# A change to a kernel

A Trainium2 kernel in raw Bass. Each change is traced through the code before it is run; then its result is given, and at the end why.

## The inputs

From the reference program:

~~~python
kernel_name = 'mk_prb_d2_jaxref_r8_7fa0b8'
~~~

The reference program's inputs, by name, type and shape:

~~~text
L0_attn_x: float32 [8, 512, 128]
L0_attn_Wk: float32 [128, 128]
L0_attn_Wq: float32 [128, 128]
L0_attn_Wv: float32 [128, 128]
L0_attn_Wo: float32 [128, 128]
L0_attn_bo: float32 [128]
L0_attn_kln_w: float32 [8]
L0_attn_kln_b: float32 [8]
L0_attn_qln_w: float32 [8]
L0_attn_qln_b: float32 [8]
L0_ffn_norm_gamma: float32 [128]
L0_ffn_slot_norm_gamma: float32 [128]
L0_ffn_slot_embeds: float32 [8, 64, 128]
L0_ffn_w1: float32 [8, 128, 512]
L0_ffn_b1: float32 [8, 512]
L0_ffn_w2: float32 [8, 512, 128]
L0_ffn_b2: float32 [8, 128]
L1_attn_w_q12: float32 [128, 256]
L1_attn_w_k12: float32 [128, 256]
L1_attn_w_v: float32 [128, 128]
L1_attn_lambda_q1: float32 [128]
L1_attn_lambda_k1: float32 [128]
L1_attn_lambda_q2: float32 [128]
L1_attn_lambda_k2: float32 [128]
L1_ffn_ln1_weight: float32 [128]
L1_ffn_ln1_bias: float32 [128]
L1_ffn_ln2_weight: float32 [128]
L1_ffn_ln2_bias: float32 [128]
L1_ffn_qkv_weight: float32 [256, 128]
L1_ffn_proj_weight: float32 [128, 128]
L1_ffn_router_weight: float32 [128, 8]
L1_ffn_moe_w1: float32 [8, 128, 512]
L1_ffn_moe_w2: float32 [8, 512, 128]
~~~

## The kernel

This version passes the check below. Parts that the changes do not touch are left out, as marked.

~~~python
from contextlib import ExitStack
import concourse.bass as bass
from concourse import mybir
ALU = mybir.AluOpType
ACT = mybir.ActivationFunctionType
F32 = mybir.dt.float32
F32R = mybir.dt.float32r
BF16 = mybir.dt.bfloat16
I32 = mybir.dt.int32
X = mybir.AxisListType.X
P = 128
B, T, D = 8, 512, 128
NT = T // P
TILES = B * NT
H, HD = 16, 8
ES, EXP, SLOTS = 512, 8, 64
HID = 512
NJ = HID // P
EPS = 1e-5
NEG = -1.0e30
# ... lines 21 to 27 stand in the diff
class Chain:
    def __init__(self, eng, sem):
        self.eng, self.sem, self.start, self.n, self.it, self.per = eng, sem, 0, 0, 0, 0
    def loop(self, it, per):
        self.start, self.n, self.it, self.per = self.start + self.n, 0, it, per
    def end_loop(self, times):
        assert self.n == self.per, (self.n, self.per)
        self.start, self.n, self.it, self.per = self.start + times * self.per, 0, 0, 0
    def link(self, ins):
        self.n += 1
        ins.then_inc(self.sem, 1)
        self.eng.wait_ge(self.sem, self.it * self.per + (self.start + self.n))
def at(half, par, per, n):
    return half * (2 * per) + (par * per + n)
G = 4
NG = H // G
SL = 32
# ... lines 45 to 72 left out
    def __init__(self, rounds, eng, sem, stream, times=1):
        self.eng, self.sem, self.names, self.times = eng, sem, rounds.streams[stream], times
# ... lines 75 to 93 left out
        for kt in range(NT):
# ... lines 95 to 156 left out
        for c, (turn, hidden, output) in enumerate(((-2.5, 0, 2), (-1.5, 1, 4), (-0.8, 3, 5))):
# ... lines 158 to 164 left out
def build(nc, x_in, wqkv_in, wo_in, bo_in, qlnw_in, qlnb_in, klnw_in, klnb_in, gam_in, sgam_in, slots_in,
          w1_in, b1_in, w2_in, b2_in, wq12_in, wk12_in, wv_in, lams_in,
          lnc_in, wqkv1_in, wproj_in, wr_in, mw1_in, mw2_in, out):
    ctx = ExitStack()
    with ctx:
        def sb(name, shape, dt=F32, at=None):
            return (at or ctx).enter_context(nc.sbuf_tensor(name, shape, dt))
        def sem(name):
            return ctx.enter_context(nc.semaphore(name))
        pair01 = [ctx.enter_context(nc.psum_tensor(f"banks{i}", [P, 2, 512], F32)) for i in range(4)]
        bank = [pair01[i // 2][:, i % 2, :] for i in range(8)]
        banks2 = [pair01[i][:] for i in range(3)]
        x = sb("x", [P, TILES + 2 * NT, D])
        ident = sb("ident", [P, P])
        st = sb("st", [P, TILES + 2 * NT, 2])
        sd = sb("sd", [P, TILES])
        rstd = sb("rstd", [P, TILES])
        bn6 = sb("bn6", [P, 8, 6])
        mv = sb("mv", [P, NT, 2])
        wo = sb("wo", [P, D])
        bo = sb("bo", [P, D])
        eps = sb("eps", [P, 1])
        turns = sem("turns")
        s_x = [sem(f"x_in{c}") for c in range(4)]
        s_w = sem("weights_in")
        s_const = sem("constants_made")
        dve_own, act_own, pool_own = sem("dve_own"), sem("act_own"), sem("pool_own")
        s_var = sem("variance_ready")
        s_sd = sem("deviation_ready")
        s_out = sem("out_written")
        memQ = ctx.enter_context(ExitStack())
        qkv = sb("qkv", [P, TILES, 3 * D], at=memQ)
# ... lines 197 to 241 stand in the diff
        xc = C("xc", [P, NT, D])
        gam, sgam = C("gam", [P, D]), C("sgam", [P, D])
        se, sn = C("se", [P, 4, D]), C("sn", [P, 4, D])
        sns = C("sns", [P, 4, 3])
        snT = C("snT", [P, ES])
        xf = C("xf", [P, TILES + 2 * NT])
        xfa = C("xfa", [P, 3, TILES])
# ... lines 249 to 256 left out
        b1, b2 = C("b1", [P, EXP * NJ]), C("b2", [P, EXP])
        hT = C("hT", [P, NJ, 512])
        pair = C("pair", [P, B, P])
# ... lines 260 to 262 left out
        C_in = sem("C_weights_in")
        C_ss, C_sd, C_snp, C_sns = sem("C_sn_sq"), sem("C_sn_sd"), sem("C_snT_psum"), sem("C_snT_sbuf")
        C_sn = sem("C_sn_ready")
        C_xf = sem("C_xf_sd")
# ... lines 267 to 272 left out
        C_hp, C_hs = sem("C_hidden_psum"), sem("C_hidden_sbuf")
        C_ep, C_es = sem("C_expert_psum"), sem("C_expert_sbuf")
        C_pp, C_ps = sem("C_pair_psum"), sem("C_pair_sbuf")
# ... lines 276 to 281 stand in the diff
        Dm = lambda name, shape, dt=F32, at=memD: sb("D_" + name, shape, dt, at=at)
        y = Dm("y", [P, TILES + 2 * NT, D])
        ao = Dm("ao", [P, TILES, D])
# ... lines 285 to 288 left out
        memD1 = ctx.enter_context(ExitStack())
        D1 = lambda name, shape, dt=F32: Dm(name, shape, dt, memD1)
# ... lines 291 to 370 left out
        memF.close()
        memD.close()
        rows_dram = nc.dram_tensor("rows_dram", (EXP * CAP, RW), F32, kind="Internal").ap()
        y_dram = nc.dram_tensor("y_dram", (2 * B * T, D), F32, kind="Internal").ap()
        block = ctx.enter_context(nc.Block())
        @block.sync
        def _(sp):
# ... lines 378 to 389 stand in the diff
                sp.dma_start(w1[:, par, :], w1_in[bass.ds(pr * (2 * P) + par * P, P), :]).then_inc(C_w[par], 16)
                sp.dma_start(w2[:, par, :, :], w2_in[bass.ds(pr * (2 * HID) + par * HID, HID), :].rearrange(
                    "(j p) d -> p j d", p=P)).then_inc(C_w[par], 16)
            expert_weights(0, 0)
            expert_weights(0, 1)
            with sp.Fori(0, B // 2) as hb:
                for par in range(2):
                    sp.wait_ge(C_ta, C_ROUNDS.passed("ta", hb, False, "u", par, 3))
                    sp.dma_start(comb_dram[bass.ds(hb * 2 + par, 1)].squeeze(0),
# ... lines 399 to 406 left out
            with sp.Fori(0, B // 2) as hb:
                for par in range(2):
                    sp.wait_ge(C_op, at(hb, par, NT, NT))
                    sp.dma_start(cst[:, par, :, :].rearrange("p m n -> p (m n)"),
                                 comb_dram[bass.ds(hb * 2 + par, 1)].squeeze(0)).then_inc(C_st[par], 16)
            sp.wait_ge(B_const, 1)
            def spread_keys(it, first):
                skips = [Skip(B_ROUNDS, sp, B_kp[g], f"K{g}", 64) for g in range(NG)] if first else None
                for item in B_ROUNDS.streams["misc"]:
# ... lines 416 to 418 left out
                    sp.wait_ge(B_me, B_ROUNDS.passed("misc", it, item in EARLY, kind, g, 0))
                    for r in range(G):
                        rows = slice(SL * r, SL * r + SL)
                        sp.dma_start(kp[rows, g % NG, r, :].bitcast(F32), kt_[rows, g % 2, :].bitcast(F32)
                                     ).then_inc(B_kp[g % NG], 16)
# ... lines 424 to 428 left out
            for g in range(NG):
                sp.wait_ge(B_kp[g], 64 * 2 * (B // 2 + 2))
            sp.sem_inc(B_end, 1)
            sp.wait_ge(B_end, 5)
# ... lines 433 to 437 left out
            for n in range(4):
                sp.dma_start(lam[:, n, :], lams_in[n, :].partition_broadcast(P)).then_inc(D_in, 16)
# ... lines 440 to 485 left out
        def _(pool):
            g = nc.gpsimd
            own = Chain(pool, pool_own)
            g.memset(eps[:], EPS).then_inc(s_const, 1)
# ... lines 490 to 495 stand in the diff
            own.link(g.tensor_copy(identb[:], ident[:]))
            own.link(g.memset(mask_q[:], 0.0))
            own.link(g.memset(mask_k[:], 1.0))
            own.link(g.affine_select(out=mask_q[:], in_=mask_q[:], compare_op=ALU.is_ge, fill=NEG, base=0,
                                     pattern=[[-1, P]], channel_multiplier=1))
            own.link(g.affine_select(out=mask_k[:], in_=mask_k[:], compare_op=ALU.is_ge, fill=0.0, base=0,
                                     pattern=[[1, P]], channel_multiplier=-1))
            g.memset(qs[:].bitcast(F32), 0.0)
            own.link(g.memset(ks[:].bitcast(F32), 0.0))
            own.link(g.memset(vp[:], 0.0))
            g.memset(ks[:].bitcast(F32).rearrange("p a t (h s) -> p (a t h) s", s=SL)[:, :, 3 * HD:3 * HD + 2], 1.0)
            own.link(g.memset(vp[:].rearrange("p a t (h s) -> p (a t h) s", s=SL)[:, :, HD:HD + 1], 1.0))
            g.memset(kp[:].bitcast(F32), 0.0).then_inc(B_const, 1)
            pool.wait_ge(B_in, 16 * 4)
# ... lines 510 to 515 left out
            pool.wait_ge(B_const, 1)
            with pool.Fori(0, B // 2) as hb:
                own.loop(hb, 2 * 8)
                for par in range(2):
                    i0 = hb * (2 * NT) + par * NT
                    g_last = NG * par + NG - 1 - PG
                    for n, padded, ready in ((1, ks, B_ks), (0, qs, B_qs)):
                        pool.wait_ge(B_mf, B_ROUNDS.passed("misc", hb, False, "KZ"[1 - n], g_last, 0))
# ... lines 524 to 540 left out
                        g.tensor_tensor(low, flat, dst[:, :, 0:HD].bitcast(F32), ALU.subtract).then_inc(ready, 1)
                        pool.wait_ge(ready, hb * 2 + (par + 1))
                    pool.wait_ge(B_pv, B_ROUNDS.passed("pv", hb, False, "pv", g_last, NT - 1))
# ... lines 544 to 548 left out
                    ins.then_inc(B_v, 1)
                    xb = x[:, bass.ds(i0, NT), :]
                    pool.wait_ge(C_os, TILES + 4)
                    g.tensor_tensor(xb, xb, bo[:].unsqueeze(1).broadcast_to([P, NT, D]), ALU.add).then_inc(B_bo, 1)
# ... lines 553 to 570 left out
            with pool.Fori(0, NT) as j:
                for par in range(2):
# ... lines 573 to 586 left out
                    g.tensor_tensor(sc[:].rearrange("p n t h -> p n t h"), sc[:],
                                    smx[:].unsqueeze(2).broadcast_to([P, 4, S1, H]), ALU.subtract).then_inc(D_sub, 1)
# ... lines 589 to 604 left out
            own.link(g.affine_select(out=tri[:], in_=tri[:], compare_op=ALU.is_gt, fill=0.0, base=0,
                                     pattern=[[1, P]], channel_multiplier=-1))
# ... lines 607 to 610 left out
            for k in range(2):
                g.iota(ids[:, k, :], pattern=[[P, TILES]], base=k * B * T, channel_multiplier=1).then_inc(F_const, 1)
# ... lines 613 to 642 left out
                                in_=yo[:, par, m, :], in_offset=None, bounds_check=2 * B * T - 1, oob_is_err=False
                            ).then_inc(G_zs[par], 16)
        @block.vector
# ... lines 646 to 708 stand in the diff
                for item in C_ROUNDS.order:
                    kind, b, u = item
                    ahead = item in C_ROUNDS.early
# ... lines 712 to 715 left out
                    if kind == "g":
                        wait(C_sp, "s", "s", b - 2, 0)
                        i0 = (it + ahead) * (2 * NT) + b * NT
                        for t in range(NT):
                            ins = v.tensor_scalar(xc[:, t, :], x[:, bass.ds(i0 + t, 1), :].squeeze(1),
                                                  st[:, bass.ds(i0 + t, 1), 0], xf[:, bass.ds(i0 + t, 1)],
# ... lines 722 to 734 left out
                    elif kind == "u" and u >= 4:
                        wait(C_tp, "turn", "u", b, u)
                        if u == 4:
                            wait(C_sp, "s", "s", b - 1, 0)
                        v.tensor_copy(disp[:, :, (u - 4) * P:(u - 3) * P],
                                      bank[C_TURN_BANKS[C_ROUNDS.streams["turn"].index(item) % 3]][:].rearrange(
                                          "p (t n) -> p t n", t=NT)).then_inc(C_td, 1)
                    if first and kind in skips and not (kind == "u" and u < 4):
                        skips[kind].after(item)
            dve_round_c(-1, True)
            with dve.Fori(0, B // 2) as it:
# ... lines 746 to 751 stand in the diff
            dve.sem_inc(C_pp, 2)
            with dve.Fori(0, EXP // 2) as pr:
                for par in range(2):
                    dve.wait_ge(C_ep, at(pr, par, 1, 1) + 1)
                    if par == 0:
                        dve.wait_ge(C_pp, pr * 2 + 2)
                    v.tensor_scalar(pair[:, :, par * SLOTS:(par + 1) * SLOTS],
                                    bank[4 + par][:].rearrange("p (b s) -> p b s", b=B),
                                    b2[:, bass.ds(pr * 2 + par, 1)], None, ALU.add).then_inc(C_es, 1)
            dve.wait_ge(C_crs, 1)
            with dve.Fori(0, B // 2) as hb:
                for par in range(2):
                    for t in range(NT):
                        i = hb * (2 * NT) + (par * NT + t)
                        xi = x[:, bass.ds(i, 1), :].squeeze(1)
                        dve.wait_ge(C_op, at(hb, par, NT, t + 1) + 2 * NT)
                        v.scalar_tensor_tensor(out=xi, in0=bank[t][:, 0:D], scalar=crs[:, bass.ds(i, 1)], in1=xi,
                                               op0=ALU.mult, op1=ALU.add).then_inc(C_os, 1)
            def dve_round(it, first):
                skips = {"q": Skip(B_ROUNDS, dve, B_mx, "q"), "m": Skip(B_ROUNDS, dve, B_md, "m"), "rows": Skip(B_ROUNDS, dve, B_m, "rows")} if first else None
                def max_q(item):
                    _, g, i = item
                    qt, hp = divmod(i, 2)
                    dve.wait_ge(B_s1, B_ROUNDS.passed("q", it, item in EARLY, "q", g, i))
                    v.tensor_reduce(mneg[:, g % 2, qt, 2 * hp:2 * hp + 2], banks2[pair_of_banks(item)][:, :, 0:(qt + 1) * P],
                                    X, ALU.max, negate=True).then_inc(B_mx, 1)
                def max_rows(item):
                    _, g, i = item
                    dve.wait_ge(B_mx, B_ROUNDS.passed("q", it, item in EARLY, "q", g, i))
                    rows = qs[:, g // NG, :, :].rearrange("p t (h s) -> p t h s", s=SL)[:, :, G * (g % NG):G * (g % NG) + G, :]
                    own.link(v.tensor_copy(rows[:, :, :, 3 * HD], mneg[:, g % 2, :, :]))
                    v.tensor_tensor(rows[:, :, :, 3 * HD + 1], mneg[:, g % 2, :, :],
                                    rows[:, :, :, 3 * HD].bitcast(F32), ALU.subtract).then_inc(B_m, 1)
                def masked(item):
                    _, g, kt = item
                    dve.wait_ge(B_ex, B_ROUNDS.passed("k", it, item in EARLY, "k", g, 2 * kt + 1))
                    w = pt[:, :, PT_AT[kt]:PT_AT[kt] + P]
                    v.scalar_tensor_tensor(out=w, in0=w, scalar=BIG, in1=mask_k[:].unsqueeze(1).broadcast_to([P, G, P]),
                                           op0=ALU.min, op1=ALU.mult).then_inc(B_md, 1)
                def normalise(g):
                    dve.wait_ge(B_mf, B_ROUNDS.passed("misc", it, False, "O", g, 0))
                    o = bank[6][:].rearrange("p (t h s) -> p t h s", t=NT, h=G)
                    own.link(v.reciprocal(orc[:], o[:, :, :, HD]))
                    if g % NG == 0:
                        dve.wait_ge(B_mf, B_ROUNDS.passed("misc", it, False, "A", g - 1, 0))
# ... lines 797 to 800 left out
                    dve.sem_inc(B_me, 1)
                def residual(g):
                    dve.wait_ge(B_mf, B_ROUNDS.passed("misc", it, False, "W", g, 0))
                    dve.wait_ge(B_bo, at(it, g // NG, 1, 1))
                    xb = x[:, bass.ds(it * (2 * NT) + (g // NG) * NT, NT), :].rearrange("p t d -> p (t d)")
                    own.link(v.tensor_tensor(xb, bank[6][:], xb, ALU.add))
                    dve.sem_inc(B_me, 1)
# ... lines 808 to 866 left out
            for n in range(2):
                ins = v.tensor_tensor_reduce(out=lam[:, 2 * n, :], in0=lam[:, 2 * n, :], in1=lam[:, 2 * n + 1, :],
                                             scale=1.0, scalar=0.0, op0=ALU.mult, op1=ALU.add,
                                             accum_out=lms[:, n:n + 1])
# ... lines 871 to 1038 left out
            def dve_round_g(it, first):
                skips = {"t": Skip(G_ROUNDS, dve, G_ts, "t"), "y": Skip(G_ROUNDS, dve, G_ys, "y")} if first else None
                for item in G_ROUNDS.order:
# ... lines 1042 to 1046 left out
                    if kind == "t":
# ... lines 1048 to 1059 left out
                        v.tensor_tensor(xl[:, e, cols], xe_c, xh[:, e, cols].bitcast(F32), ALU.subtract).then_inc(G_ts, 1)
# ... lines 1061 to 1074 left out
            with dve.Fori(0, B // 2) as hb:
                own.loop(hb, 2 * 2)
                for par in range(2):
                    dve.wait_ge(G_bk[par], hb * 32 + 32)
                    for k in range(2):
                        for t in range(NT):
                            i = hb * (2 * NT) + (par * NT + t)
                            xi = x[:, bass.ds(i, 1), :].squeeze(1)
                            ins = v.scalar_tensor_tensor(out=xi, in0=back[:, par, k, t, :], scalar=share[:, k, bass.ds(i, 1)],
                                                         in1=xi, op0=ALU.mult, op1=ALU.add)
                        own.link(ins)
                    dve.sem_inc(G_bu, 1)
                    dve.sem_inc(G_xr, 1)
            own.end_loop(B // 2)
        @block.scalar
# ... lines 1090 to 1119 stand in the diff
                skips = {"l": Skip(C_ROUNDS, act, C_ex, "l"), "s": Skip(C_ROUNDS, act, C_ss2, "s"),
                         "ta": Skip(C_ROUNDS, act, C_ta, "ta")} if first else None
                for item in C_ROUNDS.order:
# ... lines 1123 to 1128 left out
                    if kind in "xu":
                        wait(C_tp, "turn", kind, b, u)
                        src = bank[C_TURN_BANKS[C_ROUNDS.streams["turn"].index(item) % 3]][:]
                        if kind == "x":
                            a.copy(xgT[:, b, :], src).then_inc(C_ta, 1)
# ... lines 1134 to 1138 left out
                    elif kind == "l":
                        wait(C_mx, "l", "l", b, u)
                        wait(C_tp, "turn", "u", b - (u < 4), (u - 4) % 8)
                        acc = csum[:, bass.ds((it + ahead) * (2 * NT) + b * NT + u, 1)] if u < 4 else esum[:, u % 4:u % 4 + 1]
                        a.activation(ec[:, u % 4, :], bank[2 + u % 4][:], ACT.Exp, bias=nmax[:, u % 4:u % 4 + 1],
                                     accum_out=acc).then_inc(C_ex, 1)
                    else:
                        wait(C_sp, "s", "s", b, 0)
                        a.copy(slotsT[:, bass.ds(it * 2 + b, 1), :].squeeze(1), bank[6][:]).then_inc(C_ss2, 1)
                    if first:
                        skips["ta" if kind in "xu" else kind].after(item)
            act_round_c(-1, True)
            with act.Fori(0, B // 2) as it:
                act_round_c(it, False)
            act.sem_inc(C_ep, 1)
            with act.Fori(0, EXP // 2) as pr:
                for par in range(2):
                    act.wait_ge(C_ep, at(pr, par, 1, 1))
                    for j in range(NJ):
                        act.wait_ge(C_hp, at(pr, par, NJ, j + 1))
                        a.activation(hT[:, j, :], bank[j][:], ACT.Gelu,
                                     bias=b1[:, bass.ds(pr * (2 * NJ) + (par * NJ + j), 1)]).then_inc(C_hs, 1)
                for q in range(2):
                    act.wait_ge(C_pp, pr * 2 + (q + 1) + 2)
                    a.copy(eo[:, 4 * q:4 * q + 4, bass.ds(pr, 1), :].squeeze(2),
                           bank[6 + q][:].rearrange("p (b d) -> p b d", b=4)).then_inc(C_ps, 1)
            act.wait_ge(C_ps, 8 + 2)
            for n, w in enumerate((qlnw_in, klnw_in, qlnb_in, klnb_in)):
                act.dma_start(ln8[:, n, :], w.partition_broadcast(P)).then_inc(B_in, 16)
            def act_round(it, first):
                skips = {n: Skip(B_ROUNDS, act, s_, n) for n, s_ in (("k", B_ex), ("ot", B_ot), ("misc", B_me))} if first else None
                def turned(item, dst):
                    kind, g, _ = item
                    act.wait_ge(B_mf, B_ROUNDS.passed("misc", it, item in EARLY, kind, g, 0))
                    if kind == "K":
                        act.wait_ge(B_kp[(g - 2) % NG], 64 * B_ROUNDS.passed(f"K{(g - 2) % NG}", it, item in EARLY, "K", g - 2, 0))
                    a.copy(dst, bank[6][:]).then_inc(B_me, 1)
                def expo(item):
                    _, g, i = item
                    kt, hp = divmod(i, 2)
                    act.wait_ge(B_s2, B_ROUNDS.passed("k", it, item in EARLY, "k", g, i))
                    act.wait_ge(B_pv, B_ROUNDS.passed("pv", it, item in EARLY, "pv", g - 1, kt))
                    w = T - kt * P
                    a.activation(pt[:, 2 * hp:2 * hp + 2, PT_AT[kt]:PT_AT[kt] + w], banks2[pair_of_banks(item)][:, :, 0:w],
                                 ACT.Exp).then_inc(B_ex, 1)
                def out_T(item):
                    _, g, kt = item
                    act.wait_ge(B_pv, B_ROUNDS.passed("pv", it, item in EARLY, "pv", g, kt))
                    a.copy(ot[:, g % 2, :], bank[7][:]).then_inc(B_ot, 1)
# ... lines 1188 to 1207 left out
            act.sem_inc(B_end, 1)
            act.wait_ge(B_end, 5)
            act.wait_ge(D_var, 1)
            a.activation(sd[:], sd[:], ACT.Sqrt, bias=eps[:, 0:1]).then_inc(D_sd, 1)
            act.wait_ge(D_var, 2)
            a.activation(var2[:], var2[:], ACT.Sqrt, bias=eps[:, 0:1]).then_inc(D_sd, 1)
# ... lines 1214 to 1228 left out
            def act_round_d(it, first):
                skips = {"y": Skip(D_ROUNDS, act, D_ys, "y"), "misc": Skip(D_ROUNDS, act, D_me, "misc"),
                         "s": Skip(D_ROUNDS, act, D_ex, "s"), "T": Skip(D_ROUNDS, act, D_te, "T")} if first else None
                for item in D_ROUNDS.order:
# ... lines 1233 to 1246 left out
                    elif kind == "s":
                        wait(D_tf, "T", "T", b - 1, n // 2)
                        wait(D_mx, "s", "s", b, n)
                        a.activation(pr_[:, n, :], bank[2 + n % 4][:], ACT.Exp, bias=dmx[:, n:n + 1],
                                     accum_out=dsum[:, n:n + 1]).then_inc(D_ex, 1)
                    elif kind == "T":
                        wait(D_tf, "T", "T", b, n)
                        wait(D_wf, "w", "w", b - (n < 2), (n - 2) % NT)
                        a.copy(dfT[:, n % 2, :], bank[1][:]).then_inc(D_te, 1)
                    elif kind == "ge":
                        act.wait_ge(D_sub, at(it, b, 1, 1))
                        a.activation(sc[:], sc[:], ACT.Exp, scale=float(HD) ** -0.5).then_inc(D_se, 1)
# ... lines 1259 to 1265 left out
            a.activation(oms[:], oms[:], ACT.Sqrt, bias=eps[:, 0:1]).then_inc(D_rms, 1)
            act.wait_ge(D_rms, 2)
            act.sem_inc(F_aof, 2)
            with act.Fori(0, B // 2) as hb:
                for par in range(2):
                    act.wait_ge(F_aof, at(hb, par, 1, 1))
                    a.copy(aos[:, par], ao[:, bass.ds(hb * (2 * NT) + par * NT, NT), :]).then_inc(F_ao, 1)
                for par in range(2):
                    act.wait_ge(F_aof, at(hb, par, 1, 1) + 2)
                    a.copy(aoT[:, par, :], bank[par][:]).then_inc(F_at, 1)
            act.wait_ge(F_var, 1)
            a.activation(sd[:], sd[:], ACT.Sqrt, bias=eps[:, 0:1]).then_inc(F_sd, 1)
            act.sem_inc(F_rp, 2)
            with act.Fori(0, B // FQ) as hq:
                for q in range(FQ):
# ... lines 1281 to 1285 left out
                    a.copy(xs[:, q, 1, :, 0:D], xs[:, q, 0, :, 0:D]).then_inc(F_x2, 1)
# ... lines 1287 to 1311 left out
                        act.dma_start(back[:, par, k, :, :], y_dram[bass.ds(hb * (2 * T) + (par * T + k * B * T), T), :]
                                      .rearrange("(t p) d -> p t d", p=P)).then_inc(G_bk[par], 16)
        @block.tensor
# ... lines 1315 to 1342 stand in the diff
                for item in C_ROUNDS.order:
                    kind, b, u = item
                    ahead = item in C_ROUNDS.early
# ... lines 1346 to 1349 left out
                    if kind in "xu":
                        before, earlier = C_ROUNDS.place_before("turn", item, 3, first)
# ... lines 1352 to 1368 left out
                    elif kind == "l":
# ... lines 1370 to 1376 left out
                        t_.matmul(bank[2 + u % 4][:], left, right, start=True, stop=True).then_inc(C_lg, 1)
# ... lines 1378 to 1394 left out
            with pe.Fori(0, EXP // 2) as pr:
                for par in range(2):
# ... lines 1397 to 1403 left out
                    for j in range(NJ):
                        pe.wait_ge(C_hs, at(pr, par, NJ, j + 1) + 4)
                        ins = t_.matmul(bank[4 + par][:], w2[:, par, j, :], hT[:, j, :], start=(j == 0),
# ... lines 1407 to 1409 left out
                for bb in range(B):
                    if bb % 4 == 0:
                        pe.wait_ge(C_ps, pr * 2 + (bb // 4 + 1))
                    ins = t_.transpose(bank[6 + bb // 4][:, (bb % 4) * P:(bb % 4 + 1) * P], pair[:, bb, :], ident[:])
                    if bb % 4 == 3:
                        ins.then_inc(C_pp, 1)
            skips = {n: Skip(B_ROUNDS, pe, s_, n) for n, s_ in (("q", B_s1), ("k", B_s2), ("pv", B_pv), ("misc", B_mf))}
            pe.wait_ge(C_ps, 8 + 2)
            pe.sem_inc(C_os, 4)
            with pe.Fori(0, B // 2) as hb:
                for par in range(2):
                    pe.wait_ge(C_st[par], hb * 16 + 16)
                    for t in range(NT):
                        pe.wait_ge(C_os, at(hb, par, NT, t + 1))
                        for m in range(4):
                            ins = t_.matmul(bank[t][:, 0:D], cst[:, par, m, t * P:(t + 1) * P],
                                            eo[:, bass.ds(hb * 2 + par, 1), m, :].squeeze(1), start=(m == 0),
                                            stop=(m == 3))
                        ins.then_inc(C_op, 1)
            def pe_round(it, first):
                def batches(item):
                    return it * 2 + (2 * (item in EARLY) + item[1] // NG + 1)
                def free_banks(item):
                    before, earlier = B_ROUNDS.place_before("unit", item, 3, first)
                    if before:
                        pe.wait_ge(B_mx if before[0] == "q" else B_ex,
                                   B_ROUNDS.value(before[0], it, before, earlier))
                    return pair_of_banks(item)
                def scores_q(item):
# ... lines 1439 to 1441 left out
                    if i == 0:
                        pe.wait_ge(B_me, B_ROUNDS.passed("misc", it, item in EARLY, "Q", g, 0))
                        pe.wait_ge(B_kp[g % NG], 64 * B_ROUNDS.passed(f"K{g % NG}", it, item in EARLY, "K", g, 0))
# ... lines 1445 to 1450 left out
                    ins.then_inc(B_s1, 1)
                def scores_k(item):
                    _, g, i = item
                    kt, hp = divmod(i, 2)
                    ring = free_banks(item)
                    if i == 0:
                        pe.wait_ge(B_me, B_ROUNDS.passed("misc", it, item in EARLY, "Z", g, 0))
# ... lines 1458 to 1461 left out
                    ins.then_inc(B_s2, 1)
                def weigh_values(item):
                    _, g, kt = item
                    pe.wait_ge(B_md, B_ROUNDS.passed("m", it, item in EARLY, "m", g, kt))
                    if kt == 0:
                        if g % NG == 0:
                            pe.wait_ge(B_v, batches(item))
                        pe.wait_ge(B_ot, B_ROUNDS.passed("ot", it, item in EARLY, "pv", g - 1, NT - 1))
# ... lines 1470 to 1474 left out
                    ins.then_inc(B_pv, 1)
# ... lines 1476 to 1728 left out
~~~

## The check

Each version is built for the chip and then run in the instruction-level simulator with its race detector on. The run must end, and the outputs must be finite and agree with the reference within bounds. A version can fail by a data race, a semaphore race, a deadlock, NaN or inf, wrong values, a read of memory that it has not written, or a refusal by the build. The simulator fills memory that was never written with NaN and refuses most reads of bytes that still belong to an earlier tile.

## Change 1, to the kernel above

~~~diff
--- before.py
+++ after.py
@@ -21,7 +21,8 @@
 BIG = 3.0e38
 PT_AT = (0, T, 2 * T - P, 3 * T - 3 * P)
 KV, S1 = 8, 8
-NA = TILES // 2
+CHUNK = 8
+PAIRS = TILES // 2
 A_TURN_BANKS = (0, 1, 6, 7)
 RW = D + 1
 CAP = 1280
@@ -197,45 +198,18 @@
         rst8 = sb("rst8", [P, TILES, 2 * H], at=memQ)
         memA = ctx.enter_context(ExitStack())
         wqkv = sb("wqkv", [P, 3 * D], at=memA)
+        wcen = sb("wcen", [P, 3 * D], at=memA)
         wsum = sb("wsum", [P, 2 * H], at=memA)
-        xnA = sb("xnA", [P, 4, D], at=memA)
-        xTA = sb("xTA", [P, 4, P], at=memA)
+        centre = sb("centre", [P, P], at=memA)
+        xTA = sb("xTA", [P, 4, 2 * P], at=memA)
         sqA = sb("sqA", [P, 4, 2 * D], at=memA)
-        A_wc = sem("A_weights_centred")
-        A_xn = sem("A_xn_ready")
+        A_wc, A_wp, A_ws = sem("A_weights_centred"), sem("A_weights_in_psum"), sem("A_weights_in_sbuf")
+        A_rs = sem("A_rstd_of_chunk")
         A_xTp, A_xTs = sem("A_xT_in_psum"), sem("A_xT_in_sbuf")
         A_qp, A_qs = sem("A_qkv_in_psum"), sem("A_qkv_in_sbuf")
         A_sq, A_ss = sem("A_squares_ready"), sem("A_squares_summed")
-        A_var, A_sd = sem("A_all_summed"), sem("A_deviation_ready")
+        A_sd = sem("A_deviation_ready")
         A_done = sem("A_rstd_ready")
-        memA.close()
-        memB = ctx.enter_context(ExitStack())
-        Bm = lambda name, shape, dt=F32: sb("B_" + name, shape, dt, at=memB)
-        identb = Bm("identb", [P, P], BF16)
-        mask_q, mask_k = Bm("mask_q", [P, P], BF16), Bm("mask_k", [P, P])
-        lnw, lnb = Bm("lnw", [P, 2, D]), Bm("lnb", [P, 2, D])
-        ln8 = Bm("ln8", [P, 4, HD])
-        n1 = Bm("n1", [P, NT, D])
-        qs, ks = Bm("qs", [P, 2, NT, H * SL], F32R), Bm("ks", [P, 2, NT, H * SL], F32R)
-        vp = Bm("vp", [P, 2, NT, H * SL])
-        kp = Bm("kp", [P, NG, G, T], F32R)
-        kt_ = Bm("kt", [P, 2, T], F32R)
-        qt1, qt2 = Bm("qt1", [P, 2, T], F32R), Bm("qt2", [P, 2, T], F32R)
-        mneg = Bm("mneg", [P, 2, NT, G])
-        pt = Bm("pt", [P, G, NT * (NT + 1) // 2 * P])
-        ot = Bm("ot", [P, 2, T])
-        orc = Bm("orc", [P, NT, G])
-        atok = Bm("atok", [P, NT, D])
-        aT = Bm("aT", [P, T])
-        B_in, B_const = sem("B_ln_in"), sem("B_constants")
-        B_ks, B_qs, B_v, B_bo = sem("B_k_split"), sem("B_q_split"), sem("B_v_padded"), sem("B_bo_added")
-        B_mf, B_me = sem("B_misc_full"), sem("B_misc_empty")
-        B_kp = [sem(f"B_kp{i}") for i in range(NG)]
-        B_s1, B_mx, B_m = sem("B_scores_q"), sem("B_max"), sem("B_max_in_q")
-        B_s2, B_ex = sem("B_scores_k"), sem("B_exp")
-        B_md, B_pv, B_ot = sem("B_masked"), sem("B_pv"), sem("B_o_in_sbuf")
-        B_end = sem("B_over")
-        memB.close()
         memC = ctx.enter_context(ExitStack())
         C = lambda name, shape, dt=F32: sb("C_" + name, shape, dt, at=memC)
         ec = C("ec", [P, 4, 512])
@@ -276,6 +250,34 @@
         C_st, C_op, C_os = [sem("C_staged_even"), sem("C_staged_odd")], sem("C_out_psum"), sem("C_out_sbuf")
         C_crs = sem("C_sums_inverted")
         memC.close()
+        memA.close()
+        memB = ctx.enter_context(ExitStack())
+        Bm = lambda name, shape, dt=F32: sb("B_" + name, shape, dt, at=memB)
+        identb = Bm("identb", [P, P], BF16)
+        mask_q, mask_k = Bm("mask_q", [P, P], BF16), Bm("mask_k", [P, P])
+        lnw, lnb = Bm("lnw", [P, 2, D]), Bm("lnb", [P, 2, D])
+        ln8 = Bm("ln8", [P, 4, HD])
+        n1 = Bm("n1", [P, NT, D])
+        qs, ks = Bm("qs", [P, 2, NT, H * SL], F32R), Bm("ks", [P, 2, NT, H * SL], F32R)
+        vp = Bm("vp", [P, 2, NT, H * SL])
+        kp = Bm("kp", [P, NG, G, T], F32R)
+        kt_ = Bm("kt", [P, 2, T], F32R)
+        qt1, qt2 = Bm("qt1", [P, 2, T], F32R), Bm("qt2", [P, 2, T], F32R)
+        mneg = Bm("mneg", [P, 2, NT, G])
+        pt = Bm("pt", [P, G, NT * (NT + 1) // 2 * P])
+        ot = Bm("ot", [P, 2, T])
+        orc = Bm("orc", [P, NT, G])
+        atok = Bm("atok", [P, NT, D])
+        aT = Bm("aT", [P, T])
+        B_in, B_const = sem("B_ln_in"), sem("B_constants")
+        B_ks, B_qs, B_v, B_bo = sem("B_k_split"), sem("B_q_split"), sem("B_v_padded"), sem("B_bo_added")
+        B_mf, B_me = sem("B_misc_full"), sem("B_misc_empty")
+        B_kp = [sem(f"B_kp{i}") for i in range(NG)]
+        B_s1, B_mx, B_m = sem("B_scores_q"), sem("B_max"), sem("B_max_in_q")
+        B_s2, B_ex = sem("B_scores_k"), sem("B_exp")
+        B_md, B_pv, B_ot = sem("B_masked"), sem("B_pv"), sem("B_o_in_sbuf")
+        B_end = sem("B_over")
+        memB.close()
         comb_dram = nc.dram_tensor("comb_dram", (B, P, 4 * T), F32, kind="Internal").ap()
         memQ.close()
         memD = ctx.enter_context(ExitStack())
@@ -378,12 +380,8 @@
             for c in range(4):
                 sp.dma_start(x[:, 8 * c:8 * c + 8, :], x_in[8 * c * P:(8 * c + 8) * P, :].rearrange(
                     "(i p) d -> p i d", p=P)).then_inc(s_x[c], 16)
-            sp.dma_start(wqkv[:], wqkv_in).then_inc(s_w, 16)
             sp.dma_start(wo[:], wo_in).then_inc(s_w, 16)
             sp.dma_start(bo[:], bo_in.partition_broadcast(P)).then_inc(s_w, 16)
-            sp.dma_start(gam[:], gam_in.partition_broadcast(P)).then_inc(C_in, 16)
-            sp.dma_start(sgam[:], sgam_in.partition_broadcast(P)).then_inc(C_in, 16)
-            sp.dma_start(se[:], slots_in.rearrange("(i p) d -> p i d", p=P)).then_inc(C_in, 16)
             sp.dma_start(b1[:], b1_in).then_inc(C_in, 16)
             sp.dma_start(b2[:], b2_in).then_inc(C_in, 16)
             def expert_weights(pr, par):
@@ -490,6 +488,14 @@
             own.link(g.memset(ident[:], 0.0))
             g.affine_select(out=ident[:], in_=ident[:], compare_op=ALU.not_equal, fill=1.0, base=0,
                             pattern=[[-1, P]], channel_multiplier=1).then_inc(s_const, 1)
+            own.link(g.memset(centre[:], -1.0 / D))
+            g.affine_select(out=centre[:], in_=centre[:], compare_op=ALU.not_equal, fill=1.0 - 1.0 / D, base=0,
+                            pattern=[[-1, P]], channel_multiplier=1).then_inc(s_const, 1)
+            for n in range(TILES):
+                pool.wait_ge(A_qs, n + 1)
+                if n >= 4:
+                    pool.wait_ge(A_ss, n - 3)
+                g.tensor_tensor(sqA[:, n % 4, :], qkv[:, n, 0:2 * D], qkv[:, n, 0:2 * D], ALU.mult).then_inc(A_sq, 1)
             pool.wait_ge(C_ps, 8 + 2)
             for par in range(2):
                 pool.wait_ge(C_cw[par], 16 * (B // 2) + 16)
@@ -646,63 +652,65 @@
         def _(dve):
             v = nc.vector
             own = Chain(dve, dve_own)
-            dve.wait_ge(s_w, 16 * 3)
+            dve.wait_ge(A_wc, 16)
             w8 = wqkv[:, 0:2 * D].rearrange("p (h c) -> p h c", c=HD)
             own.link(v.tensor_reduce(wsum[:], w8, X, ALU.add))
             own.link(v.tensor_scalar(wsum[:], wsum[:], -1.0 / HD, None, ALU.mult))
             v.tensor_tensor(w8, w8, wsum[:].unsqueeze(2).broadcast_to([P, 2 * H, HD]), ALU.add).then_inc(A_wc, 1)
-            for c in range(4):
-                dve.wait_ge(s_x[c], 16)
-                for i in range(8):
-                    ins = v.bn_stats(bn6[:, i, :], x[:, 8 * c + i, :])
-                own.link(ins)
-                for i in range(8):
-                    ins = v.bn_aggr(st[:, 8 * c + i, :], bn6[:, i, :])
-                own.link(ins)
-            v.tensor_copy(sd[:], st[:, 0:TILES, 1]).then_inc(s_var, 1)
-            dve.wait_ge(s_sd, 1)
-            own.link(v.reciprocal(rstd[:], sd[:]))
-            dve.sem_inc(A_xTp, 4)
-            with dve.Fori(0, TILES // NA) as it:
-                for step in range(NA + 4):
-                    n = it * NA + step
-                    if step < NA:
-                        dve.wait_ge(A_xTp, n + 1)
-                        v.tensor_scalar(xnA[:, step % 4, :], x[:, bass.ds(n, 1), :].squeeze(1),
-                                        st[:, bass.ds(n, 1), 0], rstd[:, bass.ds(n, 1)],
-                                        ALU.subtract, ALU.mult).then_inc(A_xn, 1)
-                    if 3 <= step < NA + 3:
-                        dve.wait_ge(A_qp, n - 3 + 5)
-                        v.tensor_copy(qkv[:, bass.ds(n - 3, 1), :].squeeze(1), bank[2 + (step - 3) % 4][:, 0:3 * D]
-                                      ).then_inc(A_qs, 1)
-                    if step >= 4:
-                        dve.wait_ge(A_sq, n - 4 + 1)
-                        v.tensor_reduce(rst8[:, bass.ds(n - 4, 1), :].squeeze(1),
-                                        sqA[:, step % 4, :].rearrange("p (h c) -> p h c", c=HD), X, ALU.add
-                                        ).then_inc(A_ss, 1)
-            dve.wait_ge(A_sd, 1)
-            dve.wait_ge(C_in, 16 * 5)
-            for i in range(4):
-                ins = v.tensor_tensor_reduce(out=sn[:, i, :], in0=se[:, i, :], in1=se[:, i, :], scale=1.0, scalar=0.0,
-                                             op0=ALU.mult, op1=ALU.add, accum_out=sns[:, i, 0:1])
-            ins.then_inc(C_ss, 1)
-            dve.wait_ge(C_sd, 1)
-            own.link(v.tensor_scalar(sns[:, :, 2], sns[:, :, 1], 1e-12, None, ALU.max))
-            own.link(v.reciprocal(sns[:, :, 0], sns[:, :, 2]))
-            own.link(v.tensor_scalar(sns[:, :, 0], sns[:, :, 0], float(D) ** 0.5, None, ALU.mult))
-            for i in range(4):
-                ins = v.scalar_tensor_tensor(out=sn[:, i, :], in0=se[:, i, :], scalar=sns[:, i, 0:1], in1=sgam[:],
-                                             op0=ALU.mult, op1=ALU.mult)
-            ins.then_inc(C_sn, 1)
-            dve.wait_ge(C_xf, 1)
-            own.link(v.tensor_tensor(xfa[:, 1, :], xfa[:, 0, :], rstd[:], ALU.mult))
-            own.link(v.tensor_scalar(xfa[:, 1, :], xfa[:, 1, :], 1e-12, None, ALU.max))
-            own.link(v.reciprocal(xfa[:, 2, :], xfa[:, 1, :]))
-            own.link(v.scalar_tensor_tensor(out=xf[:, 0:TILES], in0=xfa[:, 2, :], scalar=float(D) ** 0.5, in1=rstd[:],
-                                            op0=ALU.mult, op1=ALU.mult))
+            def summed(n):
+                dve.wait_ge(A_sq, n + 1)
+                v.tensor_reduce(rst8[:, n, :], sqA[:, n % 4, :].rearrange("p (h c) -> p h c", c=HD), X, ALU.add
+                                ).then_inc(A_ss, 1)
+            def slot_squares():
+                dve.wait_ge(C_in, 16 * 3)
+                for i in range(4):
+                    ins = v.tensor_tensor_reduce(out=sn[:, i, :], in0=se[:, i, :], in1=se[:, i, :], scale=1.0, scalar=0.0,
+                                                 op0=ALU.mult, op1=ALU.add, accum_out=sns[:, i, 0:1])
+                ins.then_inc(C_ss, 1)
+            def slots_normed():
+                dve.wait_ge(C_sd, 1)
+                own.link(v.tensor_scalar(sns[:, :, 2], sns[:, :, 1], 1e-12, None, ALU.max))
+                own.link(v.reciprocal(sns[:, :, 0], sns[:, :, 2]))
+                own.link(v.tensor_scalar(sns[:, :, 0], sns[:, :, 0], float(D) ** 0.5, None, ALU.mult))
+                for i in range(4):
+                    ins = v.scalar_tensor_tensor(out=sn[:, i, :], in0=se[:, i, :], scalar=sns[:, i, 0:1], in1=sgam[:],
+                                                 op0=ALU.mult, op1=ALU.mult)
+                ins.then_inc(C_sn, 1)
+            def token_factors():
+                dve.wait_ge(C_xf, 1)
+                own.link(v.tensor_tensor(xfa[:, 1, :], xfa[:, 0, :], rstd[:], ALU.mult))
+                own.link(v.tensor_scalar(xfa[:, 1, :], xfa[:, 1, :], 1e-12, None, ALU.max))
+                own.link(v.reciprocal(xfa[:, 2, :], xfa[:, 1, :]))
+                own.link(v.scalar_tensor_tensor(out=xf[:, 0:TILES], in0=xfa[:, 2, :], scalar=float(D) ** 0.5, in1=rstd[:],
+                                                op0=ALU.mult, op1=ALU.mult))
             v.memset(x[:, TILES:TILES + 2 * NT, :], 0.0)
             v.memset(st[:, TILES:TILES + 2 * NT, :], 0.0)
             own.link(v.memset(xf[:, TILES:TILES + 2 * NT], 0.0))
+            n = 0
+            for c in range(4):
+                mine = slice(CHUNK * c, CHUNK * c + CHUNK)
+                dve.wait_ge(s_x[c], 16)
+                for i in range(CHUNK):
+                    ins = v.bn_stats(bn6[:, i, :], x[:, CHUNK * c + i, :])
+                own.link(ins)
+                for i in range(CHUNK):
+                    ins = v.bn_aggr(st[:, CHUNK * c + i, :], bn6[:, i, :])
+                own.link(ins)
+                v.tensor_copy(sd[:, mine], st[:, mine, 1]).then_inc(s_var, 1)
+                if c == 1:
+                    slot_squares()
+                elif c == 2:
+                    slots_normed()
+                dve.wait_ge(s_sd, c + 1)
+                v.reciprocal(rstd[:, mine], sd[:, mine]).then_inc(A_rs, 1)
+                while n < CHUNK * c - 4:
+                    summed(n)
+                    n += 1
+            dve.wait_ge(A_rs, 4)
+            token_factors()
+            while n < TILES:
+                summed(n)
+                n += 1
             def dve_round_c(it, first):
                 skips = {"g": Skip(C_ROUNDS, dve, C_xg, "g"), "l": Skip(C_ROUNDS, dve, C_mx, "l"),
                          "c": Skip(C_ROUNDS, dve, C_sc, "c"), "u": Skip(C_ROUNDS, dve, C_td, "td")} if first else None
@@ -746,6 +754,7 @@
                 own.loop(it, 2 * (2 + 4))
                 dve_round_c(it, False)
             own.end_loop(B // 2)
+            dve.wait_ge(A_sd, 1)
             dve.wait_ge(C_ex, 16 * (B // 2 + 2))
             v.reciprocal(crs[:], csum[:, 0:TILES]).then_inc(C_crs, 1)
             v.reciprocal(rst8[:], rst8[:]).then_inc(A_done, 1)
@@ -1090,30 +1099,44 @@
         def _(act):
             a = nc.scalar
             own = Chain(act, act_own)
+            act.dma_start(wqkv[:], wqkv_in).then_inc(A_wc, 16)
+            act.dma_start(gam[:], gam_in.partition_broadcast(P)).then_inc(C_in, 16)
+            act.dma_start(sgam[:], sgam_in.partition_broadcast(P)).then_inc(C_in, 16)
+            act.dma_start(se[:], slots_in.rearrange("(i p) d -> p i d", p=P)).then_inc(C_in, 16)
             act.wait_ge(s_const, 2)
-            act.wait_ge(s_var, 1)
-            a.activation(sd[:], sd[:], ACT.Sqrt, bias=eps[:, 0:1]).then_inc(s_sd, 1)
-            act.sem_inc(A_ss, 4)
-            act.sem_inc(A_qp, 4)
-            with act.Fori(0, TILES // NA) as it:
-                for step in range(NA + 3):
-                    n = it * NA + step
-                    if step < NA:
-                        act.wait_ge(A_xTp, n + 5)
-                        act.wait_ge(A_qp, n + 1)
-                        a.copy(xTA[:, step % 4, :], bank[A_TURN_BANKS[step % 4]][:, 0:P]).then_inc(A_xTs, 1)
-                    if step >= 3:
-                        act.wait_ge(A_qs, n - 3 + 5)
-                        act.wait_ge(A_ss, n - 3 + 1)
-                        a.activation(sqA[:, (step - 3) % 4, :], qkv[:, bass.ds(n - 3, 1), 0:2 * D].squeeze(1), ACT.Square
-                                     ).then_inc(A_sq, 1)
-            act.wait_ge(A_ss, TILES + 4)
-            a.activation(rst8[:], rst8[:], ACT.Sqrt, bias=eps[:, 0:1], scale=1.0 / HD).then_inc(A_sd, 1)
-            act.wait_ge(C_ss, 1)
-            a.activation(sns[:, :, 1], sns[:, :, 0], ACT.Sqrt).then_inc(C_sd, 1)
+            def turned(pair):
+                act.wait_ge(A_xTp, pair + 1)
+                if pair >= 4:
+                    act.wait_ge(A_qp, 2 * (pair - 4) + 2)
+                a.copy(xTA[:, pair % 4, :], bank[A_TURN_BANKS[pair % 4]][:, 0:2 * P]).then_inc(A_xTs, 1)
+            def deviations(c):
+                mine = slice(CHUNK * c, CHUNK * c + CHUNK)
+                act.wait_ge(s_var, c + 1)
+                a.activation(sd[:, mine], sd[:, mine], ACT.Sqrt, bias=eps[:, 0:1]).then_inc(s_sd, 1)
+            def projected(n):
+                if n % CHUNK == 0:
+                    act.wait_ge(A_rs, n // CHUNK + 1)
+                act.wait_ge(A_qp, n + 1)
+                a.activation(qkv[:, n, :], bank[2 + n % 4][:, 0:3 * D], ACT.Identity, scale=rstd[:, n:n + 1]).then_inc(A_qs, 1)
+            turned(0)
+            turned(1)
+            act.wait_ge(A_wp, 1)
+            a.copy(wcen[:], bank[5][:, 0:3 * D]).then_inc(A_ws, 1)
+            deviations(0)
+            for n in range(TILES):
+                if n % 2 == 0 and n // 2 + 2 < PAIRS:
+                    turned(n // 2 + 2)
+                projected(n)
+                if n % CHUNK == 4 and n // CHUNK < 3:
+                    deviations(n // CHUNK + 1)
+                if n == 14:
+                    act.wait_ge(C_ss, 1)
+                    a.activation(sns[:, :, 1], sns[:, :, 0], ACT.Sqrt).then_inc(C_sd, 1)
             a.activation(xfa[:, 0, :], st[:, 0:TILES, 1], ACT.Sqrt, scale=float(D)).then_inc(C_xf, 1)
             act.wait_ge(C_snp, 1)
             a.copy(snT[:], bank[0][:]).then_inc(C_sns, 1)
+            act.wait_ge(A_ss, TILES)
+            a.activation(rst8[:], rst8[:], ACT.Sqrt, bias=eps[:, 0:1], scale=1.0 / HD).then_inc(A_sd, 1)
             for par in range(2):
                 act.sem_inc(C_cw[par], 16)
             def act_round_c(it, first):
@@ -1315,28 +1338,36 @@
         def _(pe):
             t_ = nc.tensor
             pe.wait_ge(s_const, 2)
-            pe.wait_ge(A_wc, 1)
-            pe.sem_inc(A_xTs, 4)
-            pe.sem_inc(A_qs, 4)
-            pe.wait_ge(A_wc, 1)
-            with pe.Fori(0, TILES // NA) as it:
-                for step in range(NA + 2):
-                    n = it * NA + step
-                    if step < NA:
-                        pe.wait_ge(A_xn, n + 1)
-                        pe.wait_ge(A_xTs, n + 1)
-                        t_.transpose(bank[A_TURN_BANKS[step % 4]][:, 0:P], xnA[:, step % 4, :], ident[:]).then_inc(A_xTp, 1)
-                    if step >= 2:
-                        pe.wait_ge(A_xTs, n - 2 + 5)
-                        pe.wait_ge(A_qs, n - 2 + 1)
-                        t_.matmul(bank[2 + (step - 2) % 4][:, 0:3 * D], xTA[:, (step - 2) % 4, :], wqkv[:], start=True,
-                                  stop=True).then_inc(A_qp, 1)
+            def turn(pair):
+                if pair % (CHUNK // 2) == 0:
+                    pe.wait_ge(s_x[pair // (CHUNK // 2)], 16)
+                if pair >= 4:
+                    pe.wait_ge(A_xTs, pair - 3)
+                for i in range(2):
+                    ins = t_.transpose(bank[A_TURN_BANKS[pair % 4]][:, i * P:(i + 1) * P], x[:, 2 * pair + i, :], ident[:])
+                ins.then_inc(A_xTp, 1)
+            turn(0)
+            turn(1)
+            pe.wait_ge(s_const, 3)
+            pe.wait_ge(A_wc, 16 + 1)
+            t_.matmul(bank[5][:, 0:3 * D], centre[:], wqkv[:], start=True, stop=True).then_inc(A_wp, 1)
+            turn(2)
+            pe.wait_ge(A_ws, 1)
+            for n in range(TILES):
+                if n % 2 == 0 and n // 2 + 3 < PAIRS:
+                    turn(n // 2 + 3)
+                pe.wait_ge(A_xTs, n // 2 + 1)
+                if n >= 4:
+                    pe.wait_ge(A_qs, n - 3)
+                t_.matmul(bank[2 + n % 4][:, 0:3 * D], xTA[:, n // 2 % 4, n % 2 * P:(n % 2 + 1) * P], wcen[:], start=True,
+                          stop=True).then_inc(A_qp, 1)
             pe.wait_ge(C_sn, 1)
-            pe.wait_ge(A_xTs, TILES + 4)
+            pe.wait_ge(A_xTs, PAIRS)
             for i in range(4):
                 ins = t_.transpose(bank[0][:, i * P:(i + 1) * P], sn[:, i, :], ident[:])
             ins.then_inc(C_snp, 1)
             pe.wait_ge(C_sns, 1)
+            pe.wait_ge(A_qs, TILES)
             def pe_round_c(it, first):
                 skips = {"turn": Skip(C_ROUNDS, pe, C_tp, "turn"), "l": Skip(C_ROUNDS, pe, C_lg, "l"),
                          "s": Skip(C_ROUNDS, pe, C_sp, "s")} if first else None
~~~

### Trace

1. The diff in order.
- Constants: `NA` goes; `CHUNK = 8` and `PAIRS = 16` come.
- Memory: memA gains `wcen`, `centre` and a wider `xTA`, loses `xnA`, and stays open until after memC. memB moves behind both.
- SP: the loads of `wqkv` (`s_w`) and of `gam`, `sgam`, `se` (`C_in`) go. `wo`, `bo` (`s_w`) and `b1`, `b2` (`C_in`) stay.
- Pool: builds `centre` (`s_const` 3) and squares `qkv` into `sqA` (`A_sq`).
- DVE: statistics by chunk, `A_rs`, interleaved sums; the waits `s_w` 48 and `C_in` 80 go, and `C_in` 48 comes.
- DVE later: `A_sd` is awaited before the reciprocal of `rst8`.
- ACT: issues four loads, then `turned`, `deviations`, `projected`.
- PE: transposes raw `x` in pairs, makes `wcen` in bank 5, projects into banks 2 to 5.

2. Memory. memA is 1536+1536+128+512+4096+4096 = 11904 bytes per partition, now beside memC. The total of C has omitted lines, so no sum is formed. Does an early C load now hit an A tile? No, the two regions are disjoint. B reuses A's bytes, and its Pool setup and the `ln8` loads stand behind `C_ps` 10, which comes after the projections. Closed.

3. Constants. `s_const` goes 1 (eps), 2 (ident), 3 (centre). PE waits 2 before the transposes and 3 before `t_.matmul(bank[5]..., centre[:], wqkv[:])`. `own.link(g.memset(centre...))` orders the fill before the select. The matrix has diagonal 1-1/D and -1/D elsewhere, and is symmetric, so `centre.T @ wqkv` removes the column mean; multiplying raw `x` by it equals centring `x` first. The scale `rstd[:, n:n + 1]` follows in `projected`. The arithmetic holds.

4. `A_wc`. The ACT load raises it to 16; DVE waits 16, centres the heads and adds 1; PE waits 17. The order is fixed, since DVE's increment depends on the full 16. Closed.

5. Banks and `xTA`. Pairs use banks 0, 1, 6, 7. Pair 4 on bank 0 waits `A_xTs` 1, the copy of pair 0. `turned(4)` overwrites `xTA` slot 0 after `A_qp` 2, matmuls 0 and 1. Last pair 15 waits `A_xTs` 12 and `A_qp` 24. Matmul 3 uses bank 5 after `A_ws` 1, which follows the copy of the centred weights; matmul 4 on bank 2 waits `A_qs` 1; matmul 31 waits 28. Each output is at most 384 fp32, within one bank. Closed.

6. Could the interleaving deadlock? Chunk 0: DVE gives `s_var` 1, ACT gives `s_sd` 1, DVE gives `A_rs` 1, and `projected(0)` runs. At n=4 ACT does `deviations(1)`. DVE in chunk 1 then sums tiles 0 to 3, needing `A_sq` 4, hence `A_qs` 4, already given. In chunk 2, `slots_normed` waits `C_sd`, given by ACT at n=14; tiles 8 to 14 need only `A_rs` 2, already given, and `deviations(2)` at n=12 needs `s_var` 3, posted before `slots_normed`. In chunk 3, `deviations(3)` at n=20 needs `s_var` 4, and tile 24 needs `A_rs` 4. ACT reaches `C_xf` without Pool's squares of tiles 20 to 31; DVE then sums 20 to 31, and `A_ss` 32 releases the root of `rst8`. Pool tile 4 waits `A_ss` 1, met in chunk 1. No cycle.

7. Same-engine orders. `bn6` is rewritten in chunk 1 only after the linked `bn_aggr`. `token_factors` waits `A_rs` 4 before reading `rstd`. The zero memsets of `xf` end in a link and touch other columns than the later write. Pool's `sqA` squares two SBUF inputs, legal for Pool; slot 0 is rewritten at n=4 after `A_ss` 1. These close.

8. `C_in`. Its increments after the change: `sp.dma_start(b1[:], b1_in).then_inc(C_in, 16)`, the same for `b2`, and on ACT `gam`, `sgam`, `se`. That makes five loads and 80 in all. `slot_squares` says `dve.wait_ge(C_in, 16 * 3)` and then reads `se`. Must the 48 come from the three ACT loads? SP issues `b1` and `b2` without waiting for DVE or for ACT's loads in the lines shown, so `b1`, `b2` and `gam` can give 48 with `se` still in flight. Partial increments of all five can give it too. The Trainium skill's page "DMA: Bandwidth & Descriptors" says that DMAs sharing a semaphore can fill each other's count, since engines finish independently, and that completion is not FIFO per issuing engine. The old wait for 80 needed every load; the new one does not. Does something else order `se` before the read? ACT issues `se` before it gives `s_sd`, and DVE passed `s_sd` 1, but that shows issue, not landing. The wait can be met by different increments, on every schedule.

9. What the removed waits covered. The old `C_in` 80 also covered `b1`, read by ACT as the Gelu bias, and `b2`, read by DVE in `v.tensor_scalar(pair...)`. No printed line now waits for 80. The old `s_w` 48 covered `wo` and `bo`; Pool reads `bo` in the residual add behind `C_os`. No printed wait on `s_w` remains. Whether an omitted line waits on either is undecided. If nothing else orders them, these would be data races far later than chunk 1.

10. Weighing. The projection pipeline, its banks and its slots hold, and no deadlock appears. The first fault met is the DVE wait for 48 on `C_in` while two SP loads and three ACT loads all raise it with no order between the two groups. It is structural, does not depend on timing, and comes before the possible unordered reads of `b1`, `b2`, `wo` and `bo`. The race detector is expected to report the semaphore; a data race on `se` or a bias is the second possibility.

Verdict before the run: it fails with a semaphore race (chance of passing: 6 in 100).

### Result

The version failed with a semaphore race.

~~~text
SemaphoreRace: DVE (I-1347) waits for semaphore $125 C_weights_in >= 48, which can be met by Activation (I-4577) (incremented it to 16), Activation (I-4578) (incremented it to 32), Activation (I-4579) (incremented it to 48) and also by Activation (I-4579) (incremented it to 48), SP (I-58) (incremented it to 64), SP (I-59) (incremented it to 80): on hardware the wait may pass after either.
~~~

## Trying a fix

Step 8 found this: I-4577 to I-4579 are ACT's three loads, I-58 and I-59 SP's `b1` and `b2`, taking `C_in` to 80 against DVE's 48. The wait must count all five. Step 9's `s_w` gap is closed likewise, with 32 for `wo` and `bo`.

~~~diff
--- before.py
+++ after.py
@@ -663,5 +663,6 @@
                                 ).then_inc(A_ss, 1)
             def slot_squares():
-                dve.wait_ge(C_in, 16 * 3)
+                dve.wait_ge(s_w, 16 * 2)
+                dve.wait_ge(C_in, 16 * 5)
                 for i in range(4):
                     ins = v.tensor_tensor_reduce(out=sn[:, i, :], in0=se[:, i, :], in1=se[:, i, :], scale=1.0, scalar=0.0,
~~~

Five loads of 16 make exactly 80, so no smaller set can meet the wait. Two loads on `s_w` make 32. `C_ss` and `C_sn` then carry the landing of all the weights to ACT and PE. The loads are issued without waiting for DVE, so no cycle arises. The risk left is an omitted line that still counts three loads on `s_w`, or a fault that the first one hid; a pass is likely. Chance of passing: 83 in 100.

The patched version passed the check.

The run confirms that counting all five loads ends the semaphore race; the patched version was not run on a chip. The patch cures the fault, but DVE now also waits in chunk 1 for `b1`, `b2`, `wo` and `bo`, which `slot_squares` does not read, so part of the relaxed start is given up. Waits on `s_w` nearer the readers should also do. The words "all the weights" in the try are too wide: `w1` and `w2` are counted on `C_w`. No run tested the `s_w` line alone, so its need is not proven.

## Why change 1 failed

The deciding rule comes from the message: a wait that different increments can meet, with no order between them, is refused. Before the change DVE waited on `C_in` for `16 * 5`, the full sum, which only all five loads can reach.

A chip can be harmed: by the rule of the Trainium skill that step 8 cites, `se` may be read before it lands. Not run on a chip.

The trace in hindsight. The verdict before the run was right, and step 8 decided it. Step 9 left open whether omitted lines wait for `b1`, `b2`, `wo` and `bo`; the runs do not settle that. The patched version waits for all four in `slot_squares`, so its pass does not show whether such lines exist. Step 4 closed `A_wc` soundly: DVE's increment follows the full 16, and the message does not name it.

To carry over. When a wait on a semaphore shared by several DMA loads is lowered below the sum of all its increments, list every load that still raises it and check that the rest are ordered after the wait or after the increments that it counts. Also list what the old full wait covered.
